# A change to a kernel

A Trainium2 kernel in raw Bass. Each change is traced through the code before it is run; then its result is given, and at the end why.

## The inputs

From the reference program:

~~~python
kernel_name = 'mk_perceiver_d1_seqx_r4_199f71'
~~~

The reference program's inputs, by name, type and shape:

~~~text
x: float32 [32, 64, 512]
ctx_2048: float32 [32, 256, 512]
mask_BxS2_bk0: bool [32, 256]
L0_attn_wq_a_w: float32 [384, 512]
L0_attn_wq_a_b: float32 [384]
L0_attn_q_norm_w: float32 [384]
L0_attn_wq_b_w: float32 [3072, 384]
L0_attn_wq_b_b: float32 [3072]
L0_attn_wkv_a_w: float32 [192, 512]
L0_attn_wkv_a_b: float32 [192]
L0_attn_kv_norm_w: float32 [128]
L0_attn_wkv_b_w: float32 [4096, 128]
L0_attn_wo_w: float32 [512, 2048]
L0_attn_wo_b: float32 [512]
L0_ffn_gate_w: float32 [512, 8]
L0_ffn_up_w: float32 [512, 2048]
L0_ffn_down_w: float32 [2048, 512]
L0_ffn_expert_weight: float32 [512, 512]
L0_ffn_ln_gamma: float32 [512]
L0_ffn_ln_beta: float32 [512]
~~~

## The kernel

This version passes the check below. Parts that the changes do not touch are left out, as marked.

~~~python
from contextlib import ExitStack
import concourse.bass as bass
from concourse import mybir
F32 = mybir.dt.float32
F32R = mybir.dt.float32r
BF16 = mybir.dt.bfloat16
U8 = mybir.dt.uint8
U16 = mybir.dt.uint16
ALU = mybir.AluOpType
ACT = mybir.ActivationFunctionType
AX_X = mybir.AxisListType.X
P = 128
BATCH, SEQ, HID, CTX = 32, 64, 512, 256
TOK = BATCH * SEQ
PAIRS = TOK // P
KH = HID // P
HEADS, QLR, KVLR, NOPE, ROPE, VD = 16, 384, 128, 128, 64, 128
KQ = QLR // P
QKD = NOPE + ROPE
ZW = QLR + KVLR + ROPE
HP = HEADS // 2
VECTORS = HEADS + KQ
# ... lines 23 to 54 left out
RAW_A, RAW_B = 2 * HEADS * P + KQ * WQ_COLS + 6 * HID, 10 * HID
OVER_X = 10
class Memory:
    def __init__(self, nc):
# ... lines 59 to 72 left out
        wq, wvo = room([P, KQ, WQ_COLS]), room([P, HEADS, HID])
# ... lines 74 to 76 left out
        self.wq_raw = self.raw[:, 2 * HEADS * P:2 * HEADS * P + KQ * WQ_COLS].rearrange("p (k n) -> p k n", k=KQ)
        self.out_raw = self.raw[:, 2 * HEADS * P + KQ * WQ_COLS:].rearrange("p (h n) -> p h n", h=HEADS)
        unit = [P, 6 * HEADS // 4 * 32]
        self.sc, self.pT_hi = at("sc", unit, base), at("pT_hi", unit, base, F32R)
        self.pT, self.pT_lo = at("pT", unit, base + room(unit)), at("pT_lo", unit, base + room(unit), F32R)
        self.oT_hi = at("oT_hi", [P, HEADS // 4, 4 * P], base + half, F32R)
        self.wq_lo = at("wq_lo", [P, KQ, WQ_COLS], base + 2 * half, F32R)
# ... lines 84 to 90 left out
        self.wq_hi = at("wq_hi", [P, KQ, WQ_COLS], ctx, F32R)
        self.wvo_hi = at("wvo_hi", [P, HEADS, HID], ctx + wq, F32R)
        a = ctx + wq + wvo
        self.after = (a, end)
# ... lines 95 to 101 left out
        quad, part, z_in = 4 * tile, KH // 2 * room([P, 4 * P]), room([P, 4, ZW + ROPE])
# ... lines 103 to 119 left out
        self.xnT = (xnT_hi, xnT_lo[:, :, 0:part // 4].rearrange("p a (k n) -> p a k n", k=KH // 2))
# ... lines 121 to 130 left out
def stage_x(nc, ctx, A, scratch, mem, banks, w):
    sb, pair = mem.rest, mem.rest.pair
    x_all = nc.alloc_sbuf_tensor_at("x_x_all", [P, PAIRS, HID], F32, offset=mem.x_tiles)
    RING = 4
# ... lines 135 to 170 left out
    s = {n: ctx.enter_context(nc.semaphore("x_" + n)) for n in (
# ... lines 172 to 175 left out
        "scored maxed exped inverted validated p_turned pT "
# ... lines 177 to 183 left out
    ZH = ZW // 2
# ... lines 185 to 194 left out
    def sync(sp):
# ... lines 196 to 199 left out
        def load_ctxT(p):
            if p >= RING:
                sp.wait_ge(s["scored"], p - RING + 1)
# ... lines 203 to 307 left out
    def scalar(act):
        a = nc.scalar
        flat = "p k n -> p (k n)"
        def norm(k, p, dst, src):
            act.wait_ge(s[f"shift{k}"], p + 1)
            act.wait_ge(s[f"turned{k}"], p)
            a.activation(dst[:], src, ACT.Identity, scale=rstd[k][:], bias=shift[k][:]).then_inc(s[f"norm{k}"], 1)
        def turned0(p):
            act.wait_ge(s["turned0"], p + 1)
            act.wait_ge(s["scored"], p)
# ... lines 318 to 323 left out
        def exp(p):
            act.wait_ge(s["maxed"], p + 1)
            act.wait_ge(s["p_turned"], p)
            act.wait_ge(s["validated"], p)
            a.activation(probs[:], b_score[:, 0:CTX], ACT.Exp, bias=negmax[:], accum_out=esum[:]).then_inc(s["exped"], 1)
        def turned_probs(p):
            act.wait_ge(s["p_turned"], p + 1)
# ... lines 331 to 365 left out
    def vector(dve):
# ... lines 367 to 386 left out
        def latent_var(p):
            dve.wait_ge(s["q_rstd"], p)
            dve.wait_ge(s["squared"], 2 * (p + 1))
            for n, width in enumerate((QLR, KVLR)):
# ... lines 391 to 401 left out
        def maximum(p):
            dve.wait_ge(s["scored"], p + 1)
            dve.wait_ge(s["validated"], p)
            v.tensor_reduce(negmax[:], b_score[:, 0:CTX], AX_X, ALU.max, negate=True).then_inc(s["maxed"], 1)
        def validate(p):
            dve.wait_ge(s["exped"], p + 1)
            v.reciprocal(rinv[:], esum[:]).then_inc(s["inverted"], 1)
            dve.wait_ge(s["inverted"], p + 1)
            dve.wait_ge(s["maxed"], p + 1)
# ... lines 411 to 419 left out
        def bias(p, par):
            for n in range(2):
# ... lines 422 to 427 left out
                cols = slice(ZH * n, ZH * n + ZH)
                v.tensor_tensor(zb[:, par, cols], b_z[n][:, 0:ZH], qkv_b[:, cols], ALU.add).then_inc(s["z_biased"], 1)
# ... lines 430 to 456 left out
    def tensor(pe):
# ... lines 458 to 470 left out
        def project(p, par):
            (xnT1_hi, xnT1_lo) = xnT1[par]
            pe.wait_ge(s["xT1_lo"], p + 1)
            if isinstance(p, int) and p == 0:
                pe.wait_ge(s["w_lo"], 1)
            for n in range(2):
                pe.wait_ge(s["z_biased"], 2 * p)
                cols = slice(ZH * n, ZH * n + ZH)
                for k in range(KH):
                    mm = mm3(nc, b_z[n][:, 0:ZH], (xnT1_hi[:, k], xnT1_lo[:, k]), (w_hi[:, k, cols], w_lo[:, k, cols]),
                             k == 0, k == KH - 1)
                mm.then_inc(s["z_made"], 1)
        def score(p):
            pe.wait_ge(s["xT0"], p + 1)
            pe.wait_ge(s["exped"], p)
# ... lines 486 to 490 left out
            for k in range(KH):
                if p == 0 and k % 2 == 0:
                    pe.wait_ge(s[f"ctxT_first{k // 2}"], 16)
                for b in range(2):
                    rows = slice(SEQ * b, SEQ * b + SEQ)
                    mm = t.matmul(b_score[rows, 0:CTX], xnT0[:, k, rows], ctxT[:, p % RING, k, CTX * b:CTX * b + CTX],
                                  start=False, stop=k == KH - 1)
            mm.then_inc(s["scored"], 1)
        def read(p):
# ... lines 500 to 503 left out
            for c in range(chunks):
                for b in range(2):
                    rows = slice(SEQ * b, SEQ * b + SEQ)
                    mm = t.matmul(b_read[rows], pT[:, c, rows], ctx_in[:, p % RING, chunks * b + c],
                                  start=c == 0, stop=c == chunks - 1)
            mm.then_inc(s["read"], 1)
        def slot(p, par):
# ... lines 511 to 519 left out
            if has(p - 3):
                project(p - 3, 1 - par)
            pe.wait_ge(s["exped"], p + 1)
            pe.wait_ge(s["pT"], p)
            turn(b_prob, probs, CTX // P).then_inc(s["p_turned"], 1)
# ... lines 525 to 529 left out
        return dict(read=read, project=project, turn1=turn1)
# ... lines 531 to 538 left out
def stage_m(nc, ctx, A, scratch, mem, banks, w, x):
    NP_COLS = HEADS * NOPE
    T4 = 4
    TT = T4 * P
    GROUPS = PAIRS // T4
    HU = 4
    UNITS = HEADS // HU
    PE_COLS = HU * ROPE
    QB = SEQ // 2
    BLOCKS = 6 * HU
    PARTS = P // QB
    def sem_set(names):
        return {n: ctx.enter_context(nc.semaphore("m_" + n)) for n in names.split()}
    wq_hi, wq_lo, wvo_hi, wvo_lo = mem.wq_hi, mem.wq_lo, mem.wvo_hi, mem.wvo_lo
    q_bias, rope_bias, ident, causal = mem.q_bias, mem.rope_bias, mem.ident, mem.causal
    load, low, sb = mem.loads, mem.low, Area(nc, "m", *mem.after)
    z_in = load("z_in", [P, T4, ZW + ROPE])
    wo_b = load("wo_b", [P, HID])
    by_sin, swapped = low("by_sin", [P, TT]), low("swapped", [P, TT])
    cos, sin = low("cos", [P, 2 * P]), low("sin", [P, 2 * P])
    tops, mx, adds, es, rs = (low(n, [P, 2, 3, HU]) for n in "tops mx adds es rs".split())
    x1 = sb("x1", [P, T4, HID])
    oT_lo = sb("oT_lo", [P, HU, TT], F32R)
    kv_hi, kv_lo = sb.pair("kv", [P, T4, KVLR])
    keys_all = sb("keys", [P, 2, T4, PARTS, QB])
    qT = sb("qT", [P, HU, TT])
    qpe = sb("qpe", [P, HU // 2, TT])
    zT_hi, zT_lo = sb.pair("zT", [P, KQ, TT])
    sc, pT, pT_hi, pT_lo, oT_hi = mem.sc, mem.pT, mem.pT_hi, mem.pT_lo, mem.oT_hi
    def by_part(name):
        return scratch[name].rearrange("(g c t k) d -> g c k t d", c=PARTS, t=T4, k=QB)
    def part(c):
        return slice(QB * c, QB * c + QB)
    z_t = by_part("z")
    z_loaded = ctx.enter_context(nc.semaphore("m_z_loaded"))
    Z_LOADS = 32 * PARTS
    def load_z(sp, g):
        for c in range(PARTS):
            sp.dma_start(z_in[part(c), :, 0:ZW], z_t[g, c]).then_inc(z_loaded, 16)
            sp.dma_start(z_in[part(c), :, ZW:ZW + ROPE], z_t[g, c][:, :, QLR + KVLR:ZW]).then_inc(z_loaded, 16)
    b_q, b_s, b_w, b_r = ([banks.z0, banks.z1], [banks.turn0, banks.free], [banks.score, banks.prob], [banks.turn1, banks.read])
# ... lines 580 to 586 stand in the diff
    SCALE = float(QKD) ** -0.5
    def slots(eng, slot):
        for n in range(UNITS):
            slot(0, n, n)
        with eng.Fori(1, GROUPS - 1) as g:
            for n in range(UNITS):
                slot(g, n, g * UNITS + n)
        for n in range(UNITS - 1):
            slot(GROUPS - 1, n, UNITS * (GROUPS - 1) + n)
    def runs(g, n, lag=0):
        if not isinstance(g, int):
            return True
        u = UNITS * g + n - lag
        return 0 <= u < UNITS * GROUPS
    def has_next(g):
        return not isinstance(g, int) or g + 1 < GROUPS
    def of_part(oT, c):
        return oT[:].rearrange("p h (t c q) -> p c t h q", t=T4, c=PARTS)[:, c]
    def sync(sp):
        def load_tables():
            sp.dma_start(cos[:], A["rope_cos_turned"]).then_inc(s["tables"], 16)
            sp.dma_start(sin[:], A["rope_sin_turned"]).then_inc(s["tables"], 16)
            sp.dma_start(wo_b[:], bcast_rows(A["L0_attn_wo_b"])).then_inc(s["tables"], 16)
        def first_z():
            for par in range(2):
                sp.wait_ge(x["s"][f"z_stored{par}"], 32)
            load_z(sp, 0)
        def store_x2(g):
            sp.wait_ge(s["x2_done"], T4 * UNITS * (g + 1))
            for c in range(PARTS):
                sp.dma_start(x2_t[g, c], x1[part(c)]).then_inc(s["x2_stored"], 16)
        def swap(u):
            for m in range(HU // 2):
                sp.wait_ge(s["by_sin"], 2 * u + m + 1)
                sp.wait_ge(s["qpe_done"], 2 * u + m)
                for quad in range(4):
                    to, of = slice(32 * quad, 32 * quad + 32), slice(32 * (quad ^ 1), 32 * (quad ^ 1) + 32)
                    sp.dma_start(swapped[to], by_sin[of]).then_inc(s["swapped"], 16)
        def load_x1(g):
            for c in range(PARTS):
                sp.dma_start(x1[part(c)], x1_t[g, c]).then_inc(s["x1_loaded"], 16)
        def slot(g, n, u, z_read):
# ... lines 629 to 636 left out
            if n == 1 and runs(g, n, UNITS):
                store_x2(g - 1)
                sp.wait_ge(s["x2_stored"], 16 * PARTS * g)
# ... lines 640 to 644 left out
    def gpsimd(pool):
# ... lines 646 to 648 left out
        for c in range(PARTS):
            rows = causal[part(c)].rearrange("p (h k) -> p h k", k=QB)
            q.affine_select(out=rows, in_=rows, compare_op=ALU.is_ge, fill=-BIG, base=0,
                            pattern=[[0, HU], [-1, QB]], channel_multiplier=1).then_inc(s["consts"], 1)
        pool.wait_ge(s["consts"], PARTS)
        def rope_add(u, m):
            pool.wait_ge(s["by_cos"], 2 * u + m + 1)
            pool.wait_ge(s["swapped"], 64 * (2 * u + m + 1))
            q.tensor_tensor(qpe[:, m], qpe[:, m], swapped[:], ALU.add).then_inc(s["qpe_done"], 1)
        def bias_x1(g):
            pool.wait_ge(s["x1_loaded"], 16 * PARTS * (g + 1))
            for j in range(T4):
                q.tensor_tensor(x1[:, j], x1[:, j], wo_b[:], ALU.add).then_inc(s["x1_biased"], 1)
        def mask(u):
            pool.wait_ge(s["s_turned"], 2 * (u + 1))
            own = sc[:].rearrange("p (b w n) -> p b w n", b=2, w=3)[:, :, 0::2]
            q.tensor_tensor(own, own, causal[:].unsqueeze(1).unsqueeze(1).broadcast_to([P, 2, 2, HU * QB]),
                            ALU.add).then_inc(s["masked"], 1)
        def norm(u):
            pool.wait_ge(s["inverted"], u + 1)
            e = sc[:].rearrange("p (n k) -> p n k", k=QB)
            q.tensor_tensor(e, e, rs[:].rearrange("p b w h -> p (b w h)").unsqueeze(2).broadcast_to([P, BLOCKS, QB]),
                            ALU.mult).then_inc(s["normed"], 1)
        def slot(g, n, u):
            if runs(g, n, 1):
                mask(u - 1)
            rope_add(u, 0)
            if runs(g, n, 1):
                norm(u - 1)
            rope_add(u, 1)
            if n == 1:
                bias_x1(g)
        def groups():
            pool.wait_ge(s["tables"], 48)
            slots(pool, slot)
        return dict(groups=groups, rope_add=rope_add, mask=mask, norm=norm)
    def scalar(act):
        a = nc.scalar
        def latent(g, j):
            act.wait_ge(s["zq_turned"], T4 * g + j + 1)
            act.wait_ge(s["q_made"], 4 * UNITS * g)
            act.wait_ge(s["rope_made"], 2 * UNITS * g)
            a.copy(zT_hi[:, :, P * j:P * j + P],
                   b_r[j % 2][:, 0:KQ * P].rearrange("p (k n) -> p k n", k=KQ)).then_inc(s["zq_hi"], 1)
        def keys(g, half, bank):
            act.wait_ge(s[f"k_turned{half}"], g + 1)
            act.wait_ge(s["scored"], UNITS * g)
            a.copy(keys_all[:, :, 2 * half:2 * half + 2].rearrange("p x j b k -> p x (j b k)"),
                   bank[:].rearrange("p (x n) -> p x n", x=2)).then_inc(s["k_done"], 1)
        def values(g):
            act.wait_ge(z_loaded, Z_LOADS * (g + 1))
            act.wait_ge(s["pv"], UNITS * g)
            a.copy(kv_hi[:], z_in[:, :, QLR:QLR + KVLR]).then_inc(s["kv_hi"], 1)
# ... lines 702 to 708 stand in the diff
            act.wait_ge(s["pv"], u)
            a.copy(pT_hi[:], pT[:]).then_inc(s["pT_hi"], 1)
        def out(u):
            act.wait_ge(s["pv"], u + 1)
            act.wait_ge(s["projected"], T4 * u)
            for c in (2, 3, 0, 1):
                a.copy(of_part(oT_hi, c), b_o[c][:].rearrange("p (t h q) -> p t h q", t=T4, h=HU)).then_inc(s["oT_hi"], 1)
        def exp(u):
            act.wait_ge(s["shifted"], u + 1)
            a.activation(sc[:], sc[:], ACT.Exp, scale=SCALE).then_inc(s["exped"], 1)
        def slot(g, n, u, values_hi):
            head = isinstance(u, int)
            if runs(g, n, 1):
                exp(u - 1)
            for h in range(HU):
                q_part(n, u, h)
            if head and u == 0:
                for j in range(2):
                    values_hi(HEADS - w.LATE + j)
            if runs(g, n, 1):
                probs(u - 1)
            if n == 3 and has_next(g):
                for j in range(2):
                    latent(g + 1, j)
            if head and u == 1:
                for j in range(2, w.LATE):
                    values_hi(HEADS - w.LATE + j)
            if n == 3 and has_next(g):
                for j in range(2, T4):
                    latent(g + 1, j)
            if runs(g, n, 1):
                out(u - 1)
            if n == 0:
                values(g)
            if n == 3 and has_next(g):
                for half in range(2):
                    keys(g + 1, half, b_w[half])
        return dict(latent=latent, keys=keys, exp=exp,
                    groups=lambda values_hi: slots(act, lambda g, n, u: slot(g, n, u, values_hi)), q_part=q_part,
                    probs=probs, out=out)
    def vector(dve):
        v = nc.vector
        def split(lo, src, hi, done):
            v.tensor_tensor(lo, src, hi.bitcast(F32), ALU.subtract).then_inc(done, 1)
        def latent(g, j):
            dve.wait_ge(s["zq_hi"], T4 * g + j + 1)
            split(zT_lo[:, :, P * j:P * j + P], b_r[j % 2][:, 0:KQ * P].rearrange("p (k n) -> p k n", k=KQ),
                  zT_hi[:, :, P * j:P * j + P], s["zq_lo"])
        def values(g):
            dve.wait_ge(s["kv_hi"], g + 1)
            split(kv_lo[:], z_in[:, :, QLR:QLR + KVLR], kv_hi[:], s["kv_lo"])
        def rotate(n, u, m):
            def times(table, dst, done):
                v.scalar_tensor_tensor(dst.rearrange("p (b q) -> p b q", b=2),
                                       b_r[m][:].rearrange("p (b q) -> p b q", b=2),
                                       rope_bias[:, HU // 2 * n + m:HU // 2 * n + m + 1],
                                       table[:].unsqueeze(1).broadcast_to([P, 2, 2 * P]), ALU.add, ALU.mult).then_inc(s[done], 1)
            dve.wait_ge(s["rope_made"], 2 * u + m + 1)
            dve.wait_ge(s["swapped"], 64 * (2 * u + m))
            times(sin, by_sin[:], "by_sin")
            dve.wait_ge(s["scored"], u)
            times(cos, qpe[:, m], "by_cos")
        def probs(u):
            dve.wait_ge(s["pT_hi"], u + 1)
            split(pT_lo[:], pT[:], pT_hi[:], s["pT_lo"])
        def out(u, half):
            for b in range(2):
                c = 2 * half + b
                dve.wait_ge(s["oT_hi"], 4 * u + 2 * (1 - half) + b + 1)
# ... lines 778 to 787 stand in the diff
            v.transpose(pT[:], sc[:]).then_inc(s["p_turned"], 1)
        def over_keys(u, own, both, op, done, behind):
            v.tensor_reduce(both[:].rearrange("p b w h -> p (b w h)"), sc[:].rearrange("p (n k) -> p n k", k=QB), AX_X, op).then_inc(s[done], 1)
            dve.wait_ge(s[done], u + 1)
            v.tensor_copy(own[:, :, 0], both[:, :, 0]).then_inc(s[behind], 1)
            v.tensor_tensor(own[:, :, 1:3], both[:, :, 1].unsqueeze(2).broadcast_to([P, 2, 2, HU]),
                            both[:, :, 2].unsqueeze(2).broadcast_to([P, 2, 2, HU]), op).then_inc(s[behind], 1)
        def shift(u):
            dve.wait_ge(s["masked"], u + 1)
            over_keys(u, mx, tops, ALU.max, "maxed", "topped")
            dve.wait_ge(s["topped"], 2 * (u + 1))
            rows = sc[:].rearrange("p (n k) -> p n k", k=QB)
            v.tensor_tensor(rows, rows, mx[:].rearrange("p b w h -> p (b w h)").unsqueeze(2).broadcast_to([P, BLOCKS, QB]),
                            ALU.subtract).then_inc(s["shifted"], 1)
        def invert(u):
            dve.wait_ge(s["exped"], u + 1)
            dve.wait_ge(s["normed"], u)
            over_keys(u, es, adds, ALU.add, "added", "totalled")
            dve.wait_ge(s["totalled"], 2 * (u + 1))
            v.reciprocal(rs[:], es[:]).then_inc(s["inverted"], 1)
        def residual(g, u, i):
            dve.wait_ge(s["projected"], T4 * u + i + 1)
            dve.wait_ge(s["x1_biased"], T4 * g + i + 1)
            if not (isinstance(u, int) and u == 0):
                dve.wait_ge(s["x2_done"], T4 * u + i - (T4 - 1))
            v.tensor_tensor(x1[:, i], b_w[i % 2][:], x1[:, i], ALU.add).then_inc(s["x2_done"], 1)
        def slot(g, n, u, values_lo, first_var):
            head = isinstance(u, int)
            def add(i):
                if runs(g, n, 2):
                    residual(g if n >= 2 else g - 1, u - 2, i)
            if runs(g, n, 1):
                shift(u - 1)
            rotate(n, u, 1)
            if runs(g, n, 1):
                invert(u - 1)
            if head and u == 0:
                for j in range(2):
                    values_lo(HEADS - w.LATE + j)
            if runs(g, n, 1):
                turn_probs(u - 1)
# ... lines 829 to 839 left out
                    values_lo(HEADS - w.LATE + j)
            add(2)
            if n == 3 and has_next(g):
                latent(g + 1, 2)
                latent(g + 1, 3)
            add(3)
            if head and u >= UNITS * GROUPS - 3:
                first_var(2 * (u - UNITS * GROUPS + 3) + 1)
            if runs(g, n, 1):
                out(u - 1, 1)
            turn_scores(u)
            if runs(g, n, 1):
                out(u - 1, 0)
            if n == 0:
                values(g)
            rotate((n + 1) % UNITS, u + 1, 0)
        def groups(values_lo, first_var):
            rotate(0, 0, 0)
            slots(dve, lambda g, n, u: slot(g, n, u, values_lo, first_var))
        def tables():
            dve.wait_ge(s["tables"], 48)
            dve.wait_ge(s["consts"], PARTS)
        return dict(latent=latent, groups=groups, rotate=rotate, invert=invert, probs=probs, out=out,
                    turn_scores=turn_scores, turn_probs=turn_probs, shift=shift, residual=residual, tables=tables)
    def tensor(pe):
        t_ = nc.tensor
        def turn(dst, src, n):
            for k in range(n):
                last = t_.transpose(dst[:, P * k:P * k + P], src(k), ident[:])
            return last
        def turn_latent(g, j):
            pe.wait_ge(z_loaded, Z_LOADS * (g + 1))
            if j < 2:
                pe.wait_ge(s["by_cos"], 2 * UNITS * g)
            else:
                pe.wait_ge(s["zq_lo"], T4 * g + j - 1)
            turn(b_r[j % 2], lambda k: z_in[:, j, P * k:P * k + P], KQ).then_inc(s["zq_turned"], 1)
        def turn_keys(g, half, bank):
            if not (isinstance(g, int) and g == 0):
                pe.wait_ge(s["x2_done"], T4 * (UNITS * g - 2))
            for k in range(2):
# ... lines 881 to 887 stand in the diff
                pe.wait_ge(s["oT_lo"], 4 * (u - 2) + m + 1)
            elif u == 1:
                pe.wait_ge(s["by_cos"], m + 1)
# ... lines 891 to 896 stand in the diff
            for h in range(HU):
                if h < 2:
                    if isinstance(u, int) and u == 0:
                        pe.wait_ge(s["k_done"], h + 1)
                    if not (isinstance(u, int) and u < 2):
                        pe.wait_ge(s["oT_lo"], 4 * (u - 2) + 2 + h + 1)
                    elif u == 1:
                        pe.wait_ge(s["q_done"], 2 + h + 1)
                else:
                    pe.wait_ge(s["q_done"], 4 * u + h - 1)
                cols = slice(NOPE * (HU * n + h), NOPE * (HU * n + h) + NOPE)
                for k in range(KQ):
# ... lines 909 to 920 stand in the diff
        def weigh(g, u, last=False):
            pe.wait_ge(s["kv_lo"], g + 1)
            if not last:
                pe.wait_ge(s["q_done"], 4 * (u + 2))
                pe.wait_ge(s["by_cos"], 2 * (u + 2))
            pe.wait_ge(s["pT_lo"], u + 1)
            for b in range(2):
                for n, (kv, p) in enumerate(((kv_hi, pT_lo), (kv_lo, pT_hi), (kv_hi, pT_hi))):
                    for k in range(2):
                        cols = slice(2 * P * b + P * k, 2 * P * b + 2 * P)
                        of = slice(3 * P * b + 2 * P * k, 3 * P * b + 2 * P + P * k)
                        for c in range(PARTS):
                            mm = t_.matmul(b_o[c][:, cols], kv[part(c), 2 * b + k], p[part(c), of],
                                           start=n == 0 and k == 0, stop=n == 2 and k == 1)
            mm.then_inc(s["pv"], 1)
        def scores(g, u):
            pe.wait_ge(s["q_done"], 4 * (u + 1))
# ... lines 938 to 962 stand in the diff
            def project_tile(i):
                if runs(g, n, 2):
                    project(before(2)[1], u - 2, i)
            head = isinstance(u, int)
            q_unit(g, n, u)
            if n == 0 and runs(g, n, 2):
                pe.wait_ge(s["k_done"], 2 * (g + 1))
            if head and u == 0:
                for j in range(2):
                    fill_values(HEADS - w.LATE + j)
            if head and u == 2:
                pe.wait_ge(w.s["lo"], w.FILLS)
            project_tile(0)
            if n == 3 and has_next(g):
                turn_latent(g + 1, 0)
            project_tile(1)
            if n == 3 and has_next(g):
                turn_latent(g + 1, 1)
            if head and u == 1:
                for j in range(2, w.LATE):
                    fill_values(HEADS - w.LATE + j)
            project_tile(2)
            if n == 3 and has_next(g):
                turn_latent(g + 1, 2)
                turn_latent(g + 1, 3)
            project_tile(3)
            if runs(g, n, 1):
                if n == 3 and has_next(g):
                    pe.wait_ge(s["zq_lo"], T4 * (g + 2))
                weigh(before(1)[0], u - 1)
            scores(g, u)
            if n == 3 and has_next(g):
# ... lines 995 to 1006 stand in the diff
    R = 4
    KEY_FILLS = HEADS // R * KQ
    FILLS = KEY_FILLS + HEADS
    ROPE_ROUNDS = 2
    QUERY_LOADS = 6
    RAW_LOADS = QUERY_LOADS
    LATE = 5
    def __init__(self, nc, ctx, A, mem, banks):
        self.nc, self.A, self.mem, self.banks = nc, A, mem, banks
        self.vec_rows, self.vec_cols = mem.vec_rows, mem.vec_cols
        self.b_col, self.q_norm = self.vec_cols[:, 0:HEADS], self.vec_cols[:, HEADS:]
        self.s = {n: ctx.enter_context(nc.semaphore("w_" + n)) for n in
                  "vec_loaded keys_loaded raw_loaded last_loaded turned cols filled hi lo biased q_bias rope".split()}
    def bank(self, f):
        late = f - (self.FILLS - self.LATE)
        if late >= 0:
            return (self.banks.score, self.banks.prob)[late % 2]
        return self.banks.ring[f % self.R]
    def key_cols(self, f):
        first = f // self.KQ_FILLS * self.R * NOPE
        return slice(first, first + self.R * NOPE)
    def rope_cols(self, n):
        width = HEADS * ROPE // self.ROPE_ROUNDS
        return slice(HEADS * NOPE + width * n, HEADS * NOPE + width * n + width)
    KQ_FILLS = KQ
    def load_vectors(self, sp):
        sp.dma_start(self.vec_rows[:], self.A["vectors"]).then_inc(self.s["vec_loaded"], 16)
    def load_raw(self, sp, first, n, done):
        sp.dma_start(self.mem.raw[:, first:first + n], self.A["attn_raw"][:, first:first + n]).then_inc(self.s[done], 16)
    def load_keys(self, sp):
        self.load_raw(sp, 0, HEADS * P, "keys_loaded")
    def load_queries(self, sp, c):
        n = KQ * WQ_COLS // self.QUERY_LOADS
        self.load_raw(sp, 2 * HEADS * P + n * c, n, "raw_loaded")
    def load_values(self, sp):
        self.load_raw(sp, HEADS * P, HEADS * P, "last_loaded")
        out = 2 * HEADS * P + KQ * WQ_COLS
        self.load_raw(sp, out, RAW_A - out, "last_loaded")
    def load_last(self, sp):
        self.load_raw(sp, RAW_A, RAW_B, "last_loaded")
# ... lines 1047 to 1050 left out
    def fill_bias(self, pe, first, behind):
        pe.wait_ge(self.s["keys_loaded"], 16)
        pe.wait_ge(self.s["cols"], 2)
        for j in range(first, behind):
            mm = self.nc.tensor.matmul(self.banks.free[:, j:j + 1], self.mem.keys_raw[:, j], self.b_col[:, j:j + 1],
                                       start=True, stop=True)
        if behind == HEADS:
            mm.then_inc(self.s["biased"], 1)
    def columns(self, dve):
        dve.wait_ge(self.s["turned"], 1)
        self.nc.vector.tensor_copy(self.mem.rope_bias[:], self.banks.free[:, VECTORS:VECTORS + HP]).then_inc(self.s["cols"], 1)
        self.nc.vector.tensor_copy(self.vec_cols[:], self.banks.free[:, 0:VECTORS]).then_inc(self.s["cols"], 1)
    def tensor(self, pe):
        t, s, mem = self.nc.tensor, self.s, self.mem
        def fill_keys(f):
# ... lines 1066 to 1072 left out
            k, first = f % KQ, f // KQ * self.R
            for j in range(self.R):
                mm = t.matmul(self.bank(f)[:, NOPE * j:NOPE * j + NOPE],
                              mem.wq_raw[:, k, NOPE * (first + j):NOPE * (first + j) + NOPE],
                              mem.keys_raw[:, first + j], start=True, stop=True)
            mm.then_inc(s["filled"], 1)
# ... lines 1079 to 1085 left out
    def scalar(self, act):
        a, s, mem = self.nc.scalar, self.s, self.mem
        def keys_hi(f):
            act.wait_ge(s["cols"], 2)
            act.wait_ge(s["filled"], f + 1)
            a.activation(mem.wq_hi[:, f % KQ, self.key_cols(f)], self.bank(f)[:], ACT.Copy,
                         scale=self.q_norm[:, f % KQ:f % KQ + 1]).then_inc(s["hi"], 1)
# ... lines 1093 to 1096 left out
    def vector(self, dve):
        v, s, mem = self.nc.vector, self.s, self.mem
        def keys_lo(f):
            dve.wait_ge(s["hi"], f + 1)
            k, cols = f % KQ, self.key_cols(f)
            v.scalar_tensor_tensor(mem.wq_lo[:, k, cols], self.bank(f)[:], self.q_norm[:, k:k + 1], mem.wq_hi[:, k, cols].bitcast(F32),
# ... lines 1103 to 1111 left out
    def gpsimd(self, pool):
        g, s, mem = self.nc.gpsimd, self.s, self.mem
        def rope_scaled(n):
            pool.wait_ge(s["raw_loaded"], 16 * self.RAW_LOADS)
            pool.wait_ge(s["cols"], 2)
            raw = mem.wq_raw[:, :, self.rope_cols(n)]
            g.tensor_tensor(raw, raw, self.q_norm.unsqueeze(2).broadcast_to([P, KQ, HEADS * ROPE // self.ROPE_ROUNDS]),
# ... lines 1119 to 1127 left out
def stage_f(nc, ctx, A, scratch, out, mem, banks, m):
    T4 = 4
    TT = T4 * P
    GROUPS = PAIRS // T4
    LAST = GROUPS - 1
    HALF = HID // 2
# ... lines 1134 to 1173 left out
    AT = {name: c for c, name in enumerate(ORDER)}
# ... lines 1175 to 1255 left out
    def scalar(act):
# ... lines 1257 to 1281 left out
        def weigh(g, j):
# ... lines 1283 to 1287 left out
        def chunk(g, c):
            relu(g, c)
            h_round(g, c)
            if c in EXPERT:
                weigh(g, EXPERT[c])
# ... lines 1293 to 1302 left out
    def vector(dve):
# ... lines 1304 to 1321 left out
        def turned(g, j):
            dve.wait_ge(s["xT_hi"], T4 * g + j + 1)
            tok = slice(P * j, P * j + P)
# ... lines 1325 to 1387 left out
    def tensor(pe):
# ... lines 1389 to 1398 left out
        def up(g, c):
# ... lines 1400 to 1406 left out
            cols = slice(P * c, P * c + P)
            for n in range(KH):
                mm = mm3(nc, bank_u(k)[:], (up_hi[:, n, cols], up_lo[:, n, cols]),
                         (xnT_hi[:, n], xnT_lo[:, n // 2, n % 2]), n == 0, n == KH - 1)
            mm.then_inc(s["up"], 1)
        def expert(g, j):
# ... lines 1413 to 1416 left out
            cols = slice(P * j, P * j + P)
            for k in range(KH):
                mm3(nc, b_e[:, 0:NEXP + HALF], (xnT_hi[:, k, cols], xnT_lo[:, k // 2, k % 2, cols]),
                    (ex_hi[:, k, 0:NEXP + HALF], ex_lo[:, k, 0:NEXP + HALF]), k == 0, k == KH - 1)
            for k in range(KH):
                mm = mm3(nc, b_g[:, 0:HALF], (xnT_hi[:, k, cols], xnT_lo[:, k // 2, k % 2, cols]),
                         (ex_hi[:, k, NEXP + HALF:], ex_lo[:, k, NEXP + HALF:]), k == 0, k == KH - 1)
            mm.then_inc(s["expert"], 1)
        def down(g, c, j):
            slot = (KI * g + c) % 6
            cols = slice(P * j, P * j + P)
            return mm3(nc, b_d[j][:], (hT_hi[slot][:, cols], hT_lo[slot][:, cols]), (down_hi[:, c], down_lo[:, c]),
                       c == 0, c == KI - 1)
        def down_step(g, c):
# ... lines 1431 to 1435 left out
            for j in range(T4):
                if g and c == 0:
                    pe.wait_ge(s["summed"], T4 * (g - 1) + j + 1)
                mm = down(g, c, j)
            mm.then_inc(s["down"], 1)
# ... lines 1441 to 1446 left out
        def tail(g):
            if g == 0:
                pe.wait_ge(s["w_lo"], AT["down3"] + 1)
            for j in range(T4):
                if g < LAST:
                    turn(g + 1, j)
                for c in range(KI - LAG, KI):
                    if j == 0:
                        pe.wait_ge(s["h_lo"], KI * g + c + 1)
                    mm = down(g, c, j)
                mm.then_inc(s["down"], 1)
# ... lines 1458 to 1464 left out
def program(nc, A, scratch, out):
    with ExitStack() as ctx:
# ... lines 1467 to 1472 left out
        G, U = PAIRS // 4 - 1, HEADS * PAIRS // 16 - 1
        block = ctx.enter_context(nc.Block())
        @block.sync
        def _(sp):
# ... lines 1477 to 1489 left out
            sp.wait_ge(M["s"]["q_made"], 4 * (U + 1))
# ... lines 1491 to 1530 left out
        def _(act):
# ... lines 1532 to 1565 left out
            for half in range(2):
                m["keys"](0, half, M["b_q"][half])
# ... lines 1568 to 1600 left out
        def _(dve):
# ... lines 1602 to 1617 left out
            w["keys_lo"](4)
            x["latent_kv"](L - 1, 1 - L % 2)
            x["bias"](L, L % 2)
            for f in range(5, 8):
                w["keys_lo"](f)
            x["latent_var"](L)
            for f in range(8, 10):
                w["keys_lo"](f)
            x["latent_kv"](L, L % 2)
            for f in range(10, weights.KEY_FILLS):
                w["keys_lo"](f)
            for j in range(8):
                w["values_lo"](j)
            m["latent"](0, 0)
            m["latent"](0, 1)
            w["values_lo"](8)
            m["latent"](0, 2)
            m["latent"](0, 3)
            for j in range(9, HEADS - weights.LATE):
                w["values_lo"](j)
            m["tables"]()
            dve.wait_ge(weights.s["q_bias"], 1)
            f = F["vector"](dve)
            m["groups"](w["values_lo"], lambda j: f["first_var"](0, j))
            m["shift"](U - 1)
            dve.wait_ge(M["s"]["x1_biased"], PAIRS)
            f["norm0"](0, 0)
            m["invert"](U - 1)
            m["rotate"](3, U, 1)
            m["turn_probs"](U - 1)
            f["turned"](0, 0)
            f["norm0"](0, 1)
            m["residual"](G, U - 2, 0)
            f["turned"](0, 1)
            f["norm0"](0, 2)
            m["residual"](G, U - 2, 1)
            m["probs"](U - 1)
            f["turned"](0, 2)
            f["norm0"](0, 3)
            m["residual"](G, U - 2, 2)
            f["turned"](0, 3)
            m["residual"](G, U - 2, 3)
            f["split_weights"](0)
            m["out"](U - 1, 1)
            m["turn_scores"](U)
            m["out"](U - 1, 0)
            f["split_weights"](1)
            m["residual"](G, U - 1, 0)
            m["shift"](U)
            m["residual"](G, U - 1, 1)
            m["invert"](U)
            m["residual"](G, U - 1, 2)
            f["split_weights"](2)
            m["turn_probs"](U)
            f["split_weights"](3)
            f["square"](0, 0)
            m["residual"](G, U - 1, 3)
            m["probs"](U)
            f["square"](0, 1)
            m["out"](U, 1)
            m["out"](U, 0)
            f["square"](0, 2)
            m["residual"](G, U, 0)
            f["split_weights"](4)
            for i in range(1, 4):
                m["residual"](G, U, i)
            for c in range(3, 16):
                f["chunk"](0, c)
                if 4 <= c < 12:
                    f["split_weights"](c + 1)
            f["tail"](0)
            f["groups"]()
        @block.tensor
        def _(pe):
            x, w, m = X["tensor"](pe), weights.tensor(pe), M["tensor"](pe)
            x["turn1"](L - 1)
            x["project"](L - 2, L % 2)
            x["read"](L)
            w["fill_keys"](0)
            w["fill_keys"](1)
            x["project"](L - 1, 1 - L % 2)
            w["fill_keys"](2)
            x["turn1"](L)
            w["fill_keys"](3)
            x["project"](L, L % 2)
            w["fill_keys"](4)
            w["fill_keys"](5)
            for f in range(6, weights.KEY_FILLS):
                w["fill_keys"](f)
            for j in range(8):
                w["fill_values"](j)
            m["turn_latent"](0, 0)
            m["turn_latent"](0, 1)
            pe.wait_ge(X["s"]["z_biased"], 2 * PAIRS)
            for half in range(2):
                m["turn_keys"](0, half, M["b_q"][half])
            w["fill_values"](8)
            m["turn_latent"](0, 2)
            m["turn_latent"](0, 3)
            for j in range(9, HEADS - weights.LATE):
                w["fill_values"](j)
            pe.wait_ge(weights.s["rope"], weights.ROPE_ROUNDS + 2)
            m["rope_half"](0, 0, 0, 0)
            m["rope_half"](0, 0, 0, 1)
            pe.wait_ge(weights.s["rope"], 3 * weights.ROPE_ROUNDS)
            pe.wait_ge(weights.s["lo"], weights.FILLS - weights.LATE)
            m["groups"](w["fill_values"])
            f = F["tensor"](pe)
            m["q_unit"](G, 3, U)
            pe.wait_ge(M["s"]["s_turned"], 2 * U)
            f["turn"](0, 0)
            m["project"](1, U - 2, 0)
            f["turn"](0, 1)
            m["project"](1, U - 2, 1)
            pe.wait_ge(M["s"]["by_cos"], 2 * (U + 1))
            f["turn"](0, 2)
            m["project"](1, U - 2, 2)
            f["turn"](0, 3)
            m["project"](1, U - 2, 3)
# ... lines 1737 to 1743 stand in the diff
            m["project"](2, U - 1, 3)
            pe.wait_ge(F["s"]["relu"], 2)
            m["weigh"](G, U, last=True)
            f["up"](0, 2)
            for i in range(4):
                m["project"](3, U, i)
            for c in range(3, 16):
                f["chunk"](0, c)
            f["tail"](0)
            f["groups"]()
_INS = ["x", "mask_BxS2_bk0", "L0_attn_wo_b", "L0_ffn_gate_w", "L0_ffn_up_w", "L0_ffn_down_w", "L0_ffn_expert_weight", "L0_ffn_ln_gamma",
        "L0_ffn_ln_beta"]
def rope_tables():
    import numpy as np
    inv = (1.0 / np.float32(10000.0) ** (np.arange(0, ROPE, 2, dtype=np.float32) / np.float32(ROPE))).astype(np.float32)
    f = np.arange(SEQ, dtype=np.float32)[:, None] * inv[None, :]
    cos, sin = np.cos(f).astype(np.float32), np.sin(f).astype(np.float32)
    return np.concatenate([cos, cos], 1), np.concatenate([-sin, sin], 1)
def rope_tables_turned():
    import numpy as np
    cos, sin = rope_tables()
    return (np.tile(np.concatenate([t, t], 1).T.reshape(P, 2, 1, SEQ // 2), (1, 1, 4, 1)).reshape(P, 2 * P) for t in (cos, -sin))
def picks():
    import numpy as np
    one = 0x3F80
    rows = np.zeros((BATCH, TOK), np.uint16)
    rows[np.arange(TOK) // SEQ, np.arange(TOK)] = one
    return rows
def laid_out(inputs):
    import numpy as np
    ctx = np.asarray(inputs["ctx_2048"])
    q_b = np.asarray(inputs["L0_attn_wq_b_w"]).reshape(HEADS, QKD, QLR)
    kv_b = np.asarray(inputs["L0_attn_wkv_b_w"]).reshape(HEADS, 2, NOPE, KVLR)
    wo = np.asarray(inputs["L0_attn_wo_w"])
    q_bias = np.asarray(inputs["L0_attn_wq_b_b"]).reshape(HEADS, QKD)
    rows = np.concatenate([inputs["L0_attn_wq_a_b"], inputs["L0_attn_wkv_a_b"], inputs["L0_attn_kv_norm_w"]])
    return {
        "small": np.concatenate([np.concatenate([np.concatenate(rope_tables(), 1)] * 2, 0), np.tile(rows, (P, 1))], 1),
        "vectors": np.concatenate([q_bias[:, 0:NOPE], np.asarray(inputs["L0_attn_q_norm_w"]).reshape(KQ, P),
                                   q_bias[:, NOPE:].reshape(HP, P)], 0),
        "ctx_rows": ctx.reshape(PAIRS, 2, 2, P, HID).transpose(0, 3, 1, 2, 4).reshape(PAIRS, P, KH, HID),
        "ctx_turned": ctx.reshape(PAIRS, 2, CTX, KH, P).transpose(0, 4, 3, 1, 2).reshape(PAIRS, P, KH, 2 * CTX),
        "w_latent": np.concatenate([inputs["L0_attn_wq_a_w"], inputs["L0_attn_wkv_a_w"]], 0).T,
        "attn_raw": np.concatenate([
            kv_b.transpose(2, 1, 0, 3).reshape(P, 2 * HEADS * KVLR),
            np.concatenate([q_b[:, 0:NOPE].transpose(1, 2, 0).reshape(NOPE, KQ, P, HEADS).transpose(0, 1, 3, 2).reshape(P, KQ, HEADS * P),
                            q_b[:, NOPE:].reshape(HEADS * ROPE, KQ, P).transpose(2, 1, 0)], 2).reshape(P, KQ * WQ_COLS),
            wo.reshape(HID, HEADS, VD).transpose(2, 1, 0).reshape(P, HEADS * HID)], 1),
    }
def kernel(**inputs):
# ... lines 1794 to 1803 left out
    out = nc.dram_tensor("out_dram", (BATCH, SEQ, HID), F32, kind="ExternalOutput").ap()
# ... lines 1805 to 1809 left out
~~~

## The check

Each version is built for the chip and then run in the instruction-level simulator with its race detector on. The run must end, and the outputs must be finite and agree with the reference within bounds. A version can fail by a data race, a semaphore race, a deadlock, NaN or inf, wrong values, a read of memory that it has not written, or a refusal by the build. The simulator fills memory that was never written with NaN and refuses most reads of bytes that still belong to an earlier tile.

## Change 1, to the kernel above

~~~diff
--- before.py
+++ after.py
@@ -580,7 +580,7 @@
     b_o = b_q + b_r
     s = sem_set("x1_loaded x1_biased tables x2_stored setup consts "
                 "zq_turned zq_hi zq_lo k_turned0 k_turned1 k_done kv_hi kv_lo rope_made by_sin swapped by_cos "
-                "qpe_done q_made q_done scored s_turned masked maxed topped shifted exped added totalled inverted normed p_turned "
+                "qpe_done q_made q_done half_scored scored s_turned masked maxed topped shifted exped added totalled inverted normed p_turned "
                 "pT_hi pT_lo "
                 "pv oT_hi oT_lo projected x2_done")
     x1_t, x2_t = by_part("x1"), by_part("x2")
@@ -702,7 +702,7 @@
         def q_part(n, u, h):
             act.wait_ge(s["q_made"], 4 * u + h + 1)
             act.wait_ge(s["scored"], u)
-            a.activation(qT[:, h], b_q[h % 2][:], ACT.Identity,
+            a.activation(qT[:, 2 * (h % 2) + h // 2], b_q[h % 2][:], ACT.Identity,
                          bias=q_bias[:, HU * n + h:HU * n + h + 1]).then_inc(s["q_done"], 1)
         def probs(u):
             act.wait_ge(s["p_turned"], u + 1)
@@ -778,10 +778,8 @@
                 split(of_part(oT_lo, c), b_o[c][:].rearrange("p (t h q) -> p t h q", t=T4, h=HU), of_part(oT_hi, c), s["oT_lo"])
         def turn_scores(u):
             dve.wait_ge(s["scored"], u + 1)
-            to = sc[:].rearrange("p (w n) -> p w n", w=6)
-            for h in range(2):
-                v.transpose(to[:, :, P // 2 * h:P // 2 * h + P // 2],
-                            b_s[h][:, 0:3 * P].rearrange("p (w n) -> p w n", w=6)).then_inc(s["s_turned"], 1)
+            for b in range(2):
+                v.transpose(sc[:, 3 * P * b:3 * P * b + 3 * P], b_s[b][:, 0:3 * P]).then_inc(s["s_turned"], 1)
         def turn_probs(u):
             dve.wait_ge(s["normed"], u + 1)
             dve.wait_ge(s["pv"], u)
@@ -881,7 +879,7 @@
                 last = turn(bank[:, 2 * P * k:2 * P * (k + 1)],
                             lambda j: z_in[:, 2 * half + j, P * (KQ + k):P * (KQ + k + 1)], 2)
             last.then_inc(s[f"k_turned{half}"], 1)
-        def rope_half(g, n, u, m):
+        def rope_half(g, n, u, m, of=None):
             if n == 0:
                 pe.wait_ge(s["zq_lo"], T4 * (g + 1))
             if not (isinstance(u, int) and u < 2):
@@ -891,6 +889,8 @@
             first = NP_COLS + PE_COLS * n + P * m
             cols = slice(first, first + P)
             for k in range(KQ):
+                if of is not None and k == KQ - 1:
+                    pe.wait_ge(s["half_scored"], of + 1)
                 mm = mm3(nc, b_r[m][:], (wq_hi[:, k, cols], wq_lo[:, k, cols]), (zT_hi[:, k], zT_lo[:, k]), k == 0, k == KQ - 1)
             mm.then_inc(s["rope_made"], 1)
         def q_unit(g, n, u):
@@ -909,12 +909,14 @@
                     mm = mm3(nc, b_q[h % 2][:], (wq_hi[:, k, cols], wq_lo[:, k, cols]), (zT_hi[:, k], zT_lo[:, k]),
                              k == 0, k == KQ - 1)
                 mm.then_inc(s["q_made"], 1)
-        def project(n, u, i):
+        def project(n, u, i, of=None):
             pe.wait_ge(s["oT_lo"], 4 * u + 4)
             pe.wait_ge(s["x2_done"], T4 * u + i - 1 if not isinstance(u, int) or T4 * u + i else 0)
             tok = slice(P * i, P * i + P)
             for h in range(HU):
                 head = HU * n + 2 * (h % 2) + h // 2
+                if of is not None and h == HU - 1:
+                    pe.wait_ge(s["half_scored"], of + 1)
                 mm = mm3(nc, b_w[i % 2][:], (oT_hi[:, h, tok], oT_lo[:, h, tok]), (wvo_hi[:, head], wvo_lo[:, head]),
                          h == 0, h == HU - 1)
             mm.then_inc(s["projected"], 1)
@@ -938,25 +940,24 @@
             pe.wait_ge(s["qpe_done"], 2 * (u + 1))
             pe.wait_ge(s["k_done"], 2 * (g + 1))
             pe.wait_ge(s["s_turned"], 2 * u)
-            W = HU // 2 * QB
-            def cols(b, k):
-                return slice(3 * W * b + 2 * W * k, 3 * W * b + 2 * W + W * k)
-            def queries(q, b, k, c):
-                return q.rearrange("p m (t c q) -> p c t m q", t=T4, c=PARTS)[:, c, 2 * b + k:2 * b + 2]
             for b in range(2):
                 for k in range(2):
-                    for h in range(2):
-                        for c in range(PARTS):
-                            t_.matmul(b_s[h][part(c), cols(b, k)], keys_all[:, 0, 2 * b + k, c], queries(qT[:, h::2], b, k, c),
-                                      start=b == 0 and k == 0, stop=False)
-            for b in range(2):
-                for k in range(2):
-                    for h in range(2):
-                        for c in range(PARTS):
-                            of = slice(SEQ * h, SEQ * h + SEQ)
-                            mm = t_.matmul(b_s[h][part(c), cols(b, k)], keys_all[of, 1, 2 * b + k, c], queries(qpe[of], b, k, c),
-                                           start=False, stop=b == 1 and k == 1)
-            mm.then_inc(s["scored"], 1)
+                    for c in range(PARTS):
+                        t_.matmul(b_s[b][part(c), 2 * P * k:2 * P + P * k], keys_all[:, 0, 2 * b + k, c], queries(qT[:], b, k, c),
+                                  start=k == 0, stop=False)
+            rope_scores((0, 1)).then_inc(s["half_scored"], 1)
+        def queries(q, b, k, c):
+            return q.rearrange("p m (t c q) -> p c t m q", t=T4, c=PARTS)[:, c, 2 * b + k:2 * b + 2]
+        def rope_scores(heads):
+            for k in range(2):
+                for c in range(PARTS):
+                    for b, h in enumerate(heads):
+                        of = slice(SEQ * h, SEQ * h + SEQ)
+                        to = b_s[b][part(c), 0:3 * P].rearrange("p (w h n) -> p h w n", w=3, h=2)[:, h, 2 * k:2 + k]
+                        mm = t_.matmul(to, keys_all[of, 1, 2 * b + k, c], queries(qpe[of], b, k, c), start=False, stop=heads[0] == 1 and k == 1)
+            return mm
+        def scores_end():
+            rope_scores((1, 0)).then_inc(s["scored"], 1)
         def slot(g, n, u, fill_values):
             def before(lag):
                 return (g, n - lag) if n >= lag else (g - 1, n - lag + UNITS)
@@ -995,12 +996,13 @@
                 for half in range(2):
                     turn_keys(g + 1, half, b_w[half])
             ahead = (g, n + 1) if n < 3 else (g + 1, 0)
-            rope_half(*ahead, u + 1, 0)
+            rope_half(*ahead, u + 1, 0, u)
+            scores_end()
             rope_half(*ahead, u + 1, 1)
         def groups(fill_values):
             slots(pe, lambda g, n, u: slot(g, n, u, fill_values))
         return dict(turn_latent=turn_latent, turn_keys=turn_keys, rope_half=rope_half, groups=groups, q_unit=q_unit,
-                    project=project, weigh=weigh, scores=scores)
+                    project=project, weigh=weigh, scores=scores, scores_end=scores_end)
     return dict(sync=sync, gpsimd=gpsimd, scalar=scalar, vector=vector, tensor=tensor, s=s, b_q=b_q,
                 ALL=UNITS * GROUPS, X2_STORES=16 * PARTS)
 class Weights:
@@ -1737,7 +1739,9 @@
             pe.wait_ge(F["s"]["xT_lo"], 4)
             m["weigh"](G, U - 1)
             m["scores"](G, U)
-            for i in range(3):
+            m["project"](2, U - 1, 0, U)
+            m["scores_end"]()
+            for i in range(1, 3):
                 m["project"](2, U - 1, i)
             f["up"](0, 0)
             f["up"](0, 1)
~~~

### Trace

**Step 1. Hunks in order.**
1. `sem_set` gains `half_scored`.
2. `q_part` writes `qT` slot `2 * (h % 2) + h // 2` instead of slot `h`.
3. `turn_scores` makes two flat transposes, one per `b`: `b_s[b][:, 0:3 * P]` into `sc[:, 3*P*b : 3*P*b+3*P]`. `s_turned` still rises by 2.
4. `rope_half` takes `of` and waits for `half_scored` before its last `k`.
5. `project` takes `of` and waits for `half_scored` before its last head.
6. `scores` is split. The nope matmuls and `rope_scores((0, 1))` end in `half_scored`; `scores_end` runs `rope_scores((1, 0))` and ends in `scored`. The score bank index changes from head parity to `b`.
7. The PE slot places `scores_end()` between `rope_half(…, 0, u)` and `rope_half(…, 1)`.
8. The PE tail gets `scores(G, U)`, `project(2, U - 1, 0, U)`, `scores_end()`, then `project` for i = 1, 2.

**Step 2. Layout of `qT` and `sc`.** Slots for h = 0, 1, 2, 3 are 0, 2, 1, 3, so slot order holds heads 0, 2, 1, 3. Formerly bank h held heads h and h+2, and the transpose put them at columns 64h to 64h+63 of each 128-wide window, which is also 0, 2, 1, 3. The `sc` order is therefore unchanged, and `project` still maps it with `2 * (h % 2) + h // 2`. The windows also agree: k = 0 writes columns 0:256 (two t, four heads, 32 queries) and k = 1 writes 256:384, making three windows per `b`.

**Step 3. Rope columns.** The view `"p (w h n) -> p h w n"` with w=3, h=2 leaves n=64. `[:, h, 2k:2+k]` selects windows 0–1 for k = 0 and window 2 for k = 1, at columns 128w + 64h. The moving side gives (t, m, q) with m = 0, 1, which are heads h and h+2. Values, counts and partitions (64 rows of `qpe[of]` against 64 rows of `keys_all[of, 1]`) match. Both halves together cover h = 0 and h = 1 for both b.

**Step 4. Written bits.** For bank b and quadrant c, the k = 0 nope matmul has `start=True` and clears that bank × quadrant. The k = 1 matmul finds columns 256:384 clear and overwrites. No later matmul in that bank starts again, so the rope terms add. As the Trainium skill describes it, the clear covers the whole bank in the quadrants written; each `part(c)` is exactly one quadrant. Each bank and quadrant receives its `stop` in the second half.

**Step 5. Row tiles in one bank.** Could rows 0–63 and 64–127 write one bank together? The first half sends h = 0 to bank 0 and h = 1 to bank 1; the second half swaps them. The Trainium skill says different row tiles may not access one bank at once and software must separate them. Between the halves, PE waits `half_scored >= u + 1` before the last `k` of `rope_half`, and that increment is on the last matmul of the first half. Matmuls complete in program order, so the swap is separated. No conflict comes from this access.

**Step 6. In-loop waits, because `scored` now comes later.** `scored` = u+1 now needs `rope_half(u+1, 0)` to pass.
- For u+1 ≥ 2 it waits `oT_lo >= 4*(u-1)+1`. The DVE slot runs `out(u - 1, 1)`, then `turn_scores(u)`, then `out(u - 1, 0)`. The first call raises `oT_lo` to 4(u-1)+2 before `turn_scores(u)` blocks, so the wait is met.
- Trip u = 0: `by_cos >= 1`, given by the leading `rotate(0, 0, 0)`.
- Middle trip u = 7 (g=1, n=3, ahead n=0): `zq_lo >= 12`, already required by the wait before `weigh`; `oT_lo >= 25`, where `out(6, 1)` reaches 26.
- `half_scored >= u+1` is met by the `scores(g, u)` just before.
- ACT's `q_part(u+1)` and `keys(g+1)` need `scored`, but neither stands ahead of `out(u-1)` in that slot.

The loop does not stall, and `qT`, `qpe` and `keys_all` are still overwritten only after the full `scored`.

**Step 7. The tail.** PAIRS = 16, so U = 15. The PE order printed is `m["scores"](G, U)`, `m["project"](2, U - 1, 0, U)`, `m["scores_end"]()`. The first line of `project` is `pe.wait_ge(s["oT_lo"], 4 * u + 4)`, with u = 14: `oT_lo >= 60`. Unlike `rope_half`, this asks for all four splits of unit 14.

Which DVE calls supply them? The tail on that engine reads `m["out"](U - 1, 1)`, `m["turn_scores"](U)`, `m["out"](U - 1, 0)`. Each `out` performs two splits, each raising `oT_lo` by 1. Units 0 to 13 give 56; `out(14, 1)` gives 58. The last two come from `out(14, 0)`, queued after `turn_scores(15)`.

`turn_scores(15)` begins with `dve.wait_ge(s["scored"], u + 1)`, that is `scored >= 16`. The sixteenth increment now belongs to `scores_end()`, which PE issues only after `project(2, 14, 0, 15)`. Slots 0 to 14 provide 15.

So PE waits for `oT_lo` 60 with 58 present, and DVE waits for `scored` 16 with 15 present. Before the change, `scores(G, U)` itself raised `scored` to 16 before `project`, so this ring did not exist.

**Step 8. Can anything break the ring?** Among printed lines only `split(..., s["oT_lo"])` in `out` raises `oT_lo`, and only `scores_end` raises `scored`. ACT's `out(14)` supplies `oT_hi`, but the DVE queue is strict FIFO and stays blocked. The `half_scored` wait inside `project` is never reached. Both queues are static here, so no timing avoids it.

**Step 9. Weighing.** Layout, accumulation, row-tile separation and the loop waits hold. The tail has a certain cyclic wait: PE in `project(2, 14, 0)` on `oT_lo`, DVE in `turn_scores(15)` on `scored`. The forecast is a deadlock near the end of the attention stage, on every schedule.

Verdict before the run: it deadlocks (chance of passing: 3 in 100).

### Result

The version deadlocked.

~~~text
DeadlockException: Deadlock detected!
simulate(): machine quiescent with 16 timeline(s) still parked — deadlock:
  core 0 I-1341: parked on SemWait { wait: SyncWait { sync_type: semaphore, id: 199, ant_name: Some("m_s_turned"), wait_mode: sem_ge_imm, wait_value: Some(32), wait_reg: None }, receive_overhead_ns: 35 }
  core 0 I-2545: parked on SemWait { wait: SyncWait { sync_type: semaphore, id: 203, ant_name: Some("m_shifted"), wait_mode: sem_ge_imm, wait_value: Some(16), wait_reg: None }, receive_overhead_ns: 8 }
  core 0 I-4779: parked on SemWait { wait: SyncWait { sync_type: semaphore, id: 198, ant_name: Some("m_scored"), wait_mode: sem_ge_imm, wait_value: Some(16), wait_reg: None }, receive_overhead_ns: 7 }
[cut]
~~~

## Trying a fix

Step 7 found it. `m_scored` 16 is `turn_scores(15)`; `m_s_turned` 32 and `m_shifted` 16 match `mask(15)` and `exp(15)` behind it. The cut hides the wait on `oT_lo`. `scores_end` must precede `project`, with `half_scored` still separating its row tiles; this restores the earlier tail order.

~~~diff
--- before.py
+++ after.py
@@ -1740,7 +1740,7 @@
             m["weigh"](G, U - 1)
             m["scores"](G, U)
-            m["project"](2, U - 1, 0, U)
+            pe.wait_ge(M["s"]["half_scored"], U + 1)
             m["scores_end"]()
-            for i in range(1, 3):
+            for i in range(3):
                 m["project"](2, U - 1, i)
             f["up"](0, 0)
~~~

Fifteen slots and `scores(G, U)` raise `half_scored` to 16, so the new wait ends without help from another engine. `scores_end` then raises `scored` to 16, `turn_scores(15)` runs, and `out(14, 0)` brings `oT_lo` to 60 for `project`. The wait still separates the row tiles. The remaining risk is a fault of the new score layout or of the left-out tail lines that the deadlock hid; it looks small. Chance of passing: 89 in 100.

The patched version passed the check.

The pass confirms that the ring is gone, and the check found no further fault behind it; nothing was run on a chip. The patch cures the fault. It gives up the tail's filler between the halves and leaves the `of` branch of `project` unused. "`scores_end` must precede `project`" is too strong: `out(14, 0)` waits only for `oT_hi`, so the vector tail is another place to mend (the scalar tail that raises `oT_hi` is left out).

## Why change 1 failed

The deciding rule comes from the code: a wait cannot end when the increment that feeds it is queued, on another engine, behind a wait that only the waiting engine can satisfy later. Before the change `scores(G, U)` raised `scored` itself, ahead of the first `project` of unit 14; the earlier `project` calls of that tail are for unit 13. The loop's filler is safe because `rope_half` asks only for `4 * (u - 2) + m + 1` of its own `u`, which `out(u - 1, 1)` of the slot already supplies. The Trainium skill gives VectorE as strict FIFO, so a chip should hang too (not run).

The trace in hindsight. Step 7 decided it, and its counts hold: 14 units times 4 is 56, plus two splits is 58; slots 0 to 14 give 15. Step 6 also holds at u = 7: need 25, have 26. Step 8's "ACT's `out(14)` supplies `oT_hi`" rests on a scalar tail that is left out. The printed message confirms the vector side of the ring; PE's side is not in it. The patched version passes with the layout, the accumulation and the loop's row-tile lines untouched, which supports steps 2 to 6 for the simulator only.

To carry over. When a semaphore's increment is moved behind a call that itself waits, check for each remaining call site, the unrolled tail included, whether the engine feeding that wait is queued behind a wait on the moved increment, directly or through another engine. A filler that asks for 4u+4 is not interchangeable with one that asks only for the first split.
